# A change to a kernel

A Trainium2 kernel in raw Bass. Each change is traced through the code before it is run; then its result is given, and at the end why.

## The inputs

From the reference program:

~~~python
kernel_name = 'mk_audio_tower_d1_tok_audfeat512_r4_4256e5'
~~~

The reference program's inputs, by name, type and shape:

~~~text
x: float32 [128, 250, 21]
L0_tok_W: float32 [128, 336]
L0_tok_b: float32 [128]
L0_attn_B: float32 [128, 64]
L0_attn_Ct: float32 [128, 64]
L0_attn_D: float32 [128]
L0_attn_log_step: float32 [128]
L0_attn_p: complex64 [64]
L0_attn_q: complex64 [64]
L0_attn_lam: complex64 [64]
L0_ffn_Wq: float32 [128, 512]
L0_ffn_Wgate: float32 [128, 4]
L0_ffn_Wk: float32 [128, 512]
L0_ffn_Wv: float32 [128, 512]
L0_ffn_Wb: float32 [128, 8]
L0_ffn_Wa: float32 [128, 8]
L0_ffn_A_log: float32 [8]
L0_ffn_dt_bias: float32 [8]
L0_ffn_Wg: float32 [128, 512]
L0_ffn_o_norm_weight: float32 [64]
L0_ffn_Wo: float32 [512, 128]
~~~

## The kernel

This version passes the check below. Parts that the changes do not touch are left out, as marked.

~~~python
from contextlib import ExitStack
import numpy as np
import concourse.bass as bass
from concourse import mybir
ALU = mybir.AluOpType
ACT = mybir.ActivationFunctionType
AX = mybir.AxisListType
F32 = mybir.dt.float32
B = 128
T = 31
TP = 32
D = 128
NF = 21
STEPS = 250
KP = 4 * NF
NQ = 64
E = 4
H = 8
DK = 64
NC = H // 2
NS = 64
G = 4
NG = 8
DD = 4
ND = D // DD
SERIES = 8
def toks(i):
    return range(G * i, min(G * i + G, T))
# ... lines 29 to 64 left out
def pack(parts):
    at, n = {}, 0
    for k, v in parts.items():
        at[k] = (n, v.shape[1])
        n += v.shape[1]
    return at, np.ascontiguousarray(np.concatenate(list(parts.values()), axis=1))
def build(nc, xT, early, early_at, late, late_at, out):
    ctx = ExitStack()
    with ctx:
        def sb(name, shape):
            return ctx.enter_context(nc.sbuf_tensor(name, shape, F32))
        def sem(name):
            return ctx.enter_context(nc.semaphore(name))
        SY, SC = T * T, T * TP
        HEAD = E * (SY + SC)
# ... lines 80 to 82 left out
        vbuf = sb("vbuf", [128, 4096])
# ... lines 84 to 88 left out
        sq = sb("sq", [128, 4, 512])
# ... lines 90 to 99 left out
        nrm = sb("nrm", [128, 2, T])
        qnb = sb("qnb", [128, 2, TP])
        qn = sb("qn", [128, 2, TP])
        def late_(name, rows=128):
            a, n = late_at[name]
            return keep[0:rows, a:a + n]
        wproj = [late_("w%d" % i) for i in range(4)]
        wo = late_("wo").rearrange("p (c d) -> p c d", c=NC)
        AC = [(arena[:, n * HEAD:n * HEAD + E * SY].rearrange("p (e t s) -> p e t s", e=E, t=T),
               arena[:, n * HEAD + E * SY:(n + 1) * HEAD].rearrange("p (e t s) -> p e t s", e=E, t=T)) for n in range(2)]
        diag = [arena[:, n * HEAD:n * HEAD + E * SY].rearrange("p (e x) -> p e x", e=E)[:, :, 0:SY:T + 1] for n in range(2)]
        KQ = kqs[:, 0:2 * 32 * 2 * T].rearrange("p (r n x) -> p r n x", r=2, n=32)
        S1 = s1[:].rearrange("p (h b x) -> p h b x", h=2, b=TP)
        V = vbuf[:].rearrange("p (b c) -> p b c", b=TP)
        RS = vbuf[:].rearrange("p (j n) -> p j n", j=4)
        GT = gbuf[:].rearrange("p (j b t) -> p j b t", j=4, b=TP)
        GX = gbuf[:].rearrange("p (j n) -> p j n", j=4)
        KQB = kqct[:, 0:2 * T * TP].rearrange("p (x s) -> p x s", x=2 * T)
        kdiag = kqct[:, 0:T * (TP + 1):TP + 1]
        CT = kqct[:, 2 * T * TP:].rearrange("p (h b t) -> p h b t", h=2, b=TP)
        xs = arena[0:KP, 0:NQ * B].rearrange("p (q b) -> p q b", q=NQ)
# ... lines 121 to 123 left out
        def tenant(n):
            used[0] += n
            assert used[0] <= 2 * HEAD
            return arena[:, used[0] - n:used[0]]
        first = tenant(early.shape[1])
        def early_(name, rows=128):
            a, n = early_at[name]
            return first[0:rows, a:a + n]
# ... lines 132 to 141 left out
        Z = kqs[:, 0:T * D].rearrange("p (l d) -> p l d", l=T)
        RB = s1[:, 0:T * D].rearrange("p (l d) -> p l d", l=T)
        RC = vbuf[:, 0:T * D].rearrange("p (l d) -> p l d", l=T)
        RBC = gbuf[:, 0:T * D].rearrange("p (l d) -> p l d", l=T)
        toep = kqct[:, 0:ND * DD * T].rearrange("p (g c t) -> p g c t", g=ND, c=DD)
        ut = kqs[:].rearrange("p (g b) -> p g b", g=ND)
        rts = vbuf[:, 0:20 * TP].rearrange("p (c b) -> p c b", c=20)
        rt = vbuf[:, 640:640 + 20 * TP].rearrange("p (c t) -> p c t", c=20)
        scr = [vbuf[:, 1280 + 256 * n:1536 + 256 * n].rearrange("p (h t) -> p h t", h=H) for n in range(8)]
        cmp = vbuf[:, 3328:3840].rearrange("p (e f t) -> p e f t", e=E, f=E)
        psum = ctx.enter_context(nc.psum_tensor("psum", [128, 8, 512], F32))
        PA, PB, CP = (0, 1), (2, 3), 4
        early_in, late_in, out_done = sem("early_in"), sem("late_in"), sem("out_done")
        x_in = [sem("x_in%d" % n) for n in range(4)]
        step_done, z_done, zsq_done, den_done, ri_done = (sem(n) for n in ("step_done", "z_done", "zsq_done", "den_done", "ri_done"))
        rb_done, rc_done, rbc_done, wk_done = (sem(n) for n in ("rb_done", "rc_done", "rbc_done", "wk_done"))
        roots_done, at_done, atT_done, att_done = (sem(n) for n in ("roots_done", "at_done", "atT_done", "att_done"))
        taps_done, kt_done, shift_done, toep_done = (sem(n) for n in ("taps_done", "kt_done", "shift_done", "toep_done"))
        tok_done, tok_taken, var_done, sd_done, u_done = (sem(n) for n in ("tok_done", "tok_taken", "var_done", "sd_done", "u_done"))
        uT_done, uT_taken, conv_done, conv_taken = (sem(n) for n in ("uT_done", "uT_taken", "conv_done", "conv_taken"))
        hn_done, hnT_done, hnT_taken, pads_zero = (sem(n) for n in ("hn_done", "hnT_done", "hnT_taken", "pads_zero"))
        route_done, route_taken, pre_done, exp_done, routed = (sem(n) for n in ("route_done", "route_taken", "pre_done", "exp_done", "routed"))
        qk_done, qk_taken, sq_q, norm_done, norm_taken = (sem(n) for n in ("qk_done", "qk_taken", "sq_q", "norm_done", "norm_taken"))
        score_done, score_taken, kqb_done, nin_done, nrm_done = (sem(n) for n in ("score_done", "score_taken", "kqb_done", "nin_done", "nrm_done"))
        first_decay, prep_done, solved, summed, ct_done = (sem(n) for n in ("first_decay", "prep_done", "solved", "summed", "ct_done"))
        v_done, v_taken, g_done, g_taken = (sem(n) for n in ("v_done", "v_taken", "g_done", "g_taken"))
        core_done, core_sq, core_gated, ms_done, ms_taken = (sem(n) for n in ("core_done", "core_sq", "core_gated", "ms_done", "ms_taken"))
        rs_done, x_done, wo_ready, wo_done, h_done = (sem(n) for n in ("rs_done", "x_done", "wo_ready", "wo_done", "h_done"))
# ... lines 170 to 172 left out
        def groups():
            for a in range(0, T, 8):
                yield a, min(a + 8, T)
        def scale(tt, link):
            both = KQB[:, :, 0:T]
            rows = nrm[:].rearrange("p a t -> p (a t)").rearrange("p (x o) -> p x o", o=1).broadcast_to([128, 2 * T, T])
            cols = nrm[:, 0:1, :].broadcast_to([128, 2 * T, T])
            link(tt(both, both, rows, ALU.mult))
            link(tt(both, both, cols, ALU.mult))
        def products(tt, link, n):
            A, C = AC[n % 2]
            for a, z in groups():
                q = KQB[:, T + a:T + z, 0:z].rearrange("p (o t) s -> p o t s", o=1).broadcast_to([128, E, z - a, z])
                k = KQB[:, a:z, 0:z].rearrange("p (o t) s -> p o t s", o=1).broadcast_to([128, E, z - a, z])
                link(tt(C[:, :, a:z, 0:z], A[:, :, a:z, 0:z], q, ALU.mult))
                last = tt(A[:, :, a:z, 0:z], A[:, :, a:z, 0:z], k, ALU.mult)
                if z < T:
                    link(last)
            return last
        def total(tt, link, n):
            C = AC[n % 2][1]
# ... lines 194 to 203 left out
        def _(sp):
            rows = xT[0:62 * KP, :].rearrange("(q p) b -> p q b", p=KP)
            last = (STEPS - 1) * NF
            sp.dma_start(first, early).then_inc(early_in, 16)
            for n in range(3):
                sp.dma_start(xs[:, 16 * n:16 * n + 16, :], rows[:, 16 * n:16 * n + 16, :]).then_inc(x_in[n], 16)
            sp.dma_start(xs[:, 48:62, :], rows[:, 48:62, :]).then_inc(x_in[3], 16)
            sp.dma_start(xs[0:2 * NF, 62, :], xT[62 * KP:62 * KP + 2 * NF, :]).then_inc(x_in[3], 16)
            for q, p in ((62, 2), (62, 3), (63, 0), (63, 1), (63, 2), (63, 3)):
                sp.dma_start(xs[p * NF:(p + 1) * NF, q, :], xT[last:last + NF, :]).then_inc(x_in[3], 16)
            sp.dma_start(keep[:], late).then_inc(late_in, 16)
            for i in range(NG):
                sp.wait_ge(h_done, NG * (NC - 1) + i + 1)
                a, z = toks(i)[0], toks(i)[-1] + 1
                sp.dma_start(out[:, a:z, :], h[:, a:z, :]).then_inc(out_done, 16)
            sp.wait_ge(out_done, 16 * NG)
        @block.tensor
        def _(pe):
            mm = nc.tensor.matmul
            def den(i):
                if i == 0:
                    pe.wait_ge(early_in, 16)
                pe.wait_ge(zsq_done, i + 1)
                if i >= 2:
                    pe.wait_ge(ri_done, i - 1)
                a, n = toks(i)[0], len(toks(i))
                mm(psum[:, PB[i % 2], 0:n * D], early_("pair"), RB[:, a:a + n, :].rearrange("p l d -> p (l d)"),
                   start=True, stop=True).then_inc(den_done, 1)
            def tok(i):
                if i % 2 == 0:
                    pe.wait_ge(x_in[i // 2], 16 if i < 6 else 16 * 8)
                elif i < 7:
                    pe.wait_ge(x_in[i // 2 + 1], 16 if i < 5 else 16 * 8)
                if i >= 2:
                    pe.wait_ge(tok_taken, i - 1)
# ... lines 239 to 260 left out
            pe.wait_ge(at_done, 1)
            nc.tensor.transpose(psum[0:2 * T, CP + 1, 0:D], atc, early_("eye")).then_inc(atT_done, 1)
            pe.wait_ge(att_done, 1)
            mm(psum[0:T, CP + 1, D:2 * D], early_("dft", 2 * T), att[0:2 * T, :], start=True, stop=True).then_inc(taps_done, 1)
            def uT(i):
                if i == 0:
# ... lines 267 to 310 left out
            for b in range(TP):
                last = mm(psum[:, PB[b // 16], (b % 16) * 20:(b % 16) * 20 + 20], hnT[:, b].rearrange("p j t -> p (j t)"),
                          late_("wr"), start=True, stop=True, skip_group_check=True)
            last.then_inc(route_done, 1)
            def scores(c):
                if c == 0:
                    pe.wait_ge(route_taken, 2)
                elif c == 1:
                    pe.wait_ge(g_taken, 8)
                elif c == 2:
                    pe.wait_ge(qk_taken, 32)
                else:
                    pe.wait_ge(g_taken, 16)
                    pe.wait_ge(ms_taken, 8 * (c - 2))
                for g in range(5):
                    if g < 4:
                        for i in range(2):
                            for w in range(2):
                                n = 16 * c + 4 * g + 2 * i + w
                                if g or i:
                                    pe.wait_ge(qk_taken, n - 1)
                                b = 8 * g + 4 * i
                                mm(psum[:, PA[w], :], wproj[1 - w][:, c * 128:(c + 1) * 128],
                                   hnT[:, b:b + 4].rearrange("p b j t -> p (b j t)"), start=True, stop=True).then_inc(qk_done, 1)
                    if g:
                        n = 4 * c + g - 1
                        pe.wait_ge(sq_q, n + 1)
                        if g == 1 and c:
                            pe.wait_ge(norm_taken, c)
                            if c >= 2:
                                pe.wait_ge(core_gated, 2 * (c - 2))
                                pe.wait_ge(core_sq, 8 * (c - 2))
                        for i in range(8):
                            b = 8 * (g - 1) + i
                            k = 2 * ((g - 1) % 2) + i // 4
                            last = mm(psum[:, CP, 2 * b:2 * b + 2], sq[:, k, (i % 4) * 128:(i % 4 + 1) * 128],
                                      late_("head2"), start=True, stop=True, skip_group_check=True)
                        last.then_inc(norm_done, 1)
                        pe.wait_ge(qk_taken, 4 * (n + 1))
                        if g > 1:
                            pe.wait_ge(score_taken, n)
                        for i in range(8):
                            for j in range(4):
                                for hh in range(2):
                                    x = KQ[64 * hh:64 * hh + 64, (g - 1) % 2, 4 * i + j, :]
                                    last = mm(psum[32 * j:32 * j + 32, PB[hh], i * 2 * T:(i + 1) * 2 * T], x[:, 0:TP], x,
                                              start=True, stop=True, tile_position=(64 * hh, 32 * j), skip_group_check=True)
                        last.then_inc(score_done, 1)
            def values_gate(c):
                if c:
                    pe.wait_ge(h_done, NG * c)
                else:
                    pe.wait_ge(qk_taken, 16)
                for i in range(8):
                    if i:
                        pe.wait_ge(v_taken, 8 * c + i)
                    for m in range(4):
                        last = mm(psum[:, PA[0], m * 128:(m + 1) * 128], hnT[:, 4 * i + m].rearrange("p j t -> p (j t)"),
                                  wproj[2][:, c * 128:(c + 1) * 128], start=True, stop=True, skip_group_check=True)
                    last.then_inc(v_done, 1)
                    if i:
                        pe.wait_ge(g_taken, 8 * c + i)
                    mm(psum[:, PA[1], :], wproj[3][:, c * 128:(c + 1) * 128],
                       hnT[:, 4 * i:4 * i + 4].rearrange("p b j t -> p (b j t)"), start=True, stop=True).then_inc(g_done, 1)
            def core(c):
                pe.wait_ge(ct_done, 2 * c + 2)
                pe.wait_ge(v_taken, 8 * c + 8)
                pe.wait_ge(norm_taken, min(c + 3, NC))
                for r in range(2):
                    if r or c:
                        pe.wait_ge(core_gated, 2 * c + r)
                        pe.wait_ge(core_sq, 4 * (2 * c + r))
                    for i in range(16):
                        b = 16 * r + i
                        for hh in range(2):
                            for j in range(4):
                                last = mm(psum[64 * hh:64 * hh + 64, CP + j, i * TP:(i + 1) * TP],
                                          V[32 * j:32 * j + 32, b, 64 * hh:64 * hh + 64], CT[32 * j:32 * j + 32, hh, b, :],
                                          start=True, stop=True, tile_position=(32 * j, 64 * hh), skip_group_check=True)
                    last.then_inc(core_done, 1)
                pe.wait_ge(score_taken, 4 * min(c + 3, NC))
                for i in range(8):
                    pe.wait_ge(core_sq, 8 * c + i + 1)
                    if i >= 2:
                        pe.wait_ge(ms_taken, 8 * c + i - 1)
                    mm(psum[:, PB[i % 2], :], late_("headsum"), sq[:, i % 4, :], start=True, stop=True).then_inc(ms_done, 1)
                pe.wait_ge(x_done, 2 * c + 2)
                pe.wait_ge(wo_ready, 1)
                pe.wait_ge(qk_taken, 16 * min(c + 3, NC))
                pe.wait_ge(g_taken, 8 * c + 8)
                for i in range(NG):
                    if i >= 2:
                        pe.wait_ge(h_done, NG * c + i - 1)
                    for m, t in enumerate(toks(i)):
                        last = mm(psum[:, PA[i % 2], m * D:(m + 1) * D], GT[:, :, :, t].rearrange("p j b -> p (j b)"),
                                  wo[:, c, :], start=True, stop=True, skip_group_check=True)
                    last.then_inc(wo_done, 1)
            scores(0)
            values_gate(0)
            scores(1)
            scores(2)
            core(0)
            values_gate(1)
            scores(3)
            core(1)
            values_gate(2)
            core(2)
            values_gate(3)
            core(3)
        @block.scalar
        def _(act):
            steps = [0]
            def link(ins):
                steps[0] += 1
                ins.then_inc(act_step, 1)
                act.wait_ge(act_step, steps[0])
            f = nc.scalar.activation
            def log_and_exp():
                nc.scalar.preload_act_table_set("natural_log_exp_and_others")
            log_and_exp()
            act.wait_ge(early_in, 16)
            f(step, early_("lstep_row"), ACT.Exp).then_inc(step_done, 1)
            f(ws[:, 7:8], early_("lstep_col"), ACT.Exp).then_inc(step_done, 1)
            for i in range(NG):
                a, n = toks(i)[0], len(toks(i))
                act.wait_ge(z_done, i + 1)
                f(RB[:, a:a + n, :], Z[:, a:a + n, :], ACT.Square).then_inc(zsq_done, 1)
            def ln_root(k, i):
                a, z = toks(i)[0], toks(i)[-1] + 1
                act.wait_ge(var_done, NG * k + i + 1)
                link(f(lnv[:, a:z], ln2[:, a:z, 1], ACT.Ln, bias=early_("eps")))
                f(lnr[:, a:z], lnv[:, a:z], ACT.Exp, scale=-0.5).then_inc(sd_done, 1)
            def ln_apply(k, i, done):
                act.wait_ge(lnm_done, NG * k + i + 1)
                for t in toks(i)[2:]:
                    o = u[:, t, :] if k else u1[:, :, t, :]
                    x = h[:, t, :] if k else h[:, t, :].rearrange("p (g c) -> p g c", c=DD)
                    last = f(o, x, ACT.Identity, scale=lnr[:, t:t + 1], bias=lnm[:, t:t + 1])
                last.then_inc(done, 1)
            def inverse(i):
                a, n = toks(i)[0], len(toks(i))
                act.wait_ge(den_done, i + 1)
                r = RC[:, a:a + n, :]
                link(f(r, psum[:, PB[i % 2], 0:n * D].rearrange("p (l d) -> p l d", l=n), ACT.Ln))
                f(r, r, ACT.Exp, scale=-1.0).then_inc(rinv_done, 1)
            inverse(0)
            inverse(1)
# ... lines 458 to 464 left out
            for i in range(NG):
# ... lines 466 to 468 left out
                f(ut[0:DD * T, 4 * i:4 * i + 4, :], psum[0:DD * T, PB[i % 2], :].rearrange("p (g b) -> p g b", g=4),
                  ACT.Copy).then_inc(uT_taken, 1)
            for i in range(NG):
                ln_root(1, i)
# ... lines 473 to 475 left out
            for i in range(NG):
                a, n = toks(i)[0], len(toks(i))
                act.wait_ge(hnT_done, i + 1)
                f(hnT[:, :, :, a:a + n].rearrange("p b j t -> p t j b"),
                  psum[:, PA[i % 2], 0:n * D].rearrange("p (t j b) -> p t j b", t=n, j=4), ACT.Copy).then_inc(hnT_taken, 1)
            act.wait_ge(route_done, 1)
            for k in range(2):
                f(rts[:, :, 16 * k:16 * k + 16].rearrange("p c b -> p b c"),
                  psum[:, PB[k], 0:320].rearrange("p (b c) -> p b c", b=16), ACT.Copy).then_inc(route_taken, 1)
            act.wait_ge(pre_done, 1)
            f(scr[0][:, 0:4, :], scr[0][:, 0:4, :], ACT.Exp).then_inc(exp_done, 1)
            f(scr[1], rt[:, 4:12, :], ACT.Exp, scale=-1.0).then_inc(exp_done, 1)
            f(scr[2], scr[2], ACT.Exp).then_inc(exp_done, 1)
            f(late_("alog"), late_("alog"), ACT.Exp).then_inc(exp_done, 1)
            act.wait_ge(pre_done, 2)
            f(decay[:], decay[:], ACT.Exp).then_inc(exp_done, 1)
            def scores(c):
                for g in range(5):
                    if g < 4:
                        n = 4 * c + g
                        if n >= 2:
                            act.wait_ge(score_done, n - 1)
                            act.wait_ge(norm_done, n - 1)
                        for i in range(2):
                            for w in range(2):
                                act.wait_ge(qk_done, 4 * n + 2 * i + w + 1)
                                f(KQ[:, g % 2, 16 * i:16 * i + 16, w * T:(w + 1) * T],
                                  psum[:, PA[w], :].rearrange("p (n t) -> p n t", t=TP)[:, :, 0:T], ACT.Silu).then_inc(qk_taken, 1)
                            act.wait_ge(qk_taken, 4 * n + 2 * i + 2)
                            if n == 0:
                                act.wait_ge(pads_zero, 1)
                            if g == 0 and c >= 3 and i == 0:
                                act.wait_ge(ms_done, 8 * (c - 2))
                            last = f(sq[:, 2 * (g % 2) + i, :].rearrange("p (n t) -> p n t", t=TP)[:, :, 0:T],
                                     KQ[:, g % 2, 16 * i:16 * i + 16, T:2 * T], ACT.Square)
                        last.then_inc(sq_q, 1)
                    if g:
                        n = 4 * c + g - 1
                        if g == 1 and c:
                            act.wait_ge(kqb_done, 2 * c)
                        act.wait_ge(score_done, n + 1)
                        f(S1[:, :, 8 * (g - 1):8 * g, :].rearrange("p h b x -> p h (b x)"),
                          psum[:, PB[0]:PB[0] + 2, 0:16 * T], ACT.Copy).then_inc(score_taken, 1)
                if c:
                    act.wait_ge(kqb_done, 2 * c)
                f(qnb[:], psum[:, CP, 0:64].rearrange("p (b h) -> p h b", h=2), ACT.Copy).then_inc(norm_taken, 1)
            def norms(n):
                act.wait_ge(nin_done, n + 1)
                if n:
                    act.wait_ge(prep_done, n)
                log_and_exp()
                link(f(nin[:], nin[:], ACT.Ln))
                f(nrm[:], nin[:], ACT.Exp, scale=-0.5).then_inc(nrm_done, 1)
            def values_gate(c):
                if c == 0:
                    act.wait_ge(routed, 1)
                if c:
                    act.wait_ge(x_done, 2 * c)
                    act.wait_ge(wo_done, NG * c)
                for i in range(8):
                    act.wait_ge(v_done, 8 * c + i + 1)
                    f(V[:, 4 * i:4 * i + 4, :].rearrange("p b c -> p (b c)"), psum[:, PA[0], :], ACT.Silu).then_inc(v_taken, 1)
                    act.wait_ge(g_done, 8 * c + i + 1)
                    f(GT[:, :, 4 * i:4 * i + 4, :].rearrange("p j b t -> p b j t"),
                      psum[:, PA[1], :].rearrange("p (b j t) -> p b j t", b=4, j=4), ACT.Silu).then_inc(g_taken, 1)
            def core(c):
                def square(i):
                    act.wait_ge(core_done, 2 * c + i // 4 + 1)
                    if i >= 4:
                        act.wait_ge(ms_done, 8 * c + i - 3)
                    f(sq[:, i % 4, :], psum[:, CP + i % 4, :], ACT.Square).then_inc(core_sq, 1)
                def log_ms(i):
                    act.wait_ge(ms_done, 8 * c + i + 1)
                    act.wait_ge(core_done, 2 * c + 2)
                    f(RS[:, i % 4, 512 * (i // 4):512 * (i // 4) + 512], psum[:, PB[i % 2], :], ACT.Ln,
                      scale=1.0 / DK, bias=late_("eps")).then_inc(ms_taken, 1)
                def inverse_rms(r):
                    act.wait_ge(ms_taken, 8 * c + 4 * r + 4)
                    t = RS[:, :, 512 * r:512 * r + 512]
                    f(t, t, ACT.Exp, scale=-0.5).then_inc(rs_done, 1)
                act.wait_ge(norm_done, 4 * min(c + 3, NC))
                log_and_exp()
                for i in range(4):
                    square(i)
                for i in range(4):
                    log_ms(i)
                    square(4 + i)
                inverse_rms(0)
                for i in range(4, 8):
                    log_ms(i)
                inverse_rms(1)
            scores(0)
            norms(0)
            values_gate(0)
            norms(1)
            scores(1)
            norms(2)
            norms(3)
            scores(2)
            norms(4)
            core(0)
            values_gate(1)
            norms(5)
            scores(3)
            norms(6)
            core(1)
            values_gate(2)
            norms(7)
            core(2)
            values_gate(3)
            core(3)
        @block.gpsimd
        def _(pool):
            steps = [0]
            def link(ins):
                steps[0] += 1
                ins.then_inc(pool_step, 1)
                pool.wait_ge(pool_step, steps[0])
            tt = nc.gpsimd.tensor_tensor
            for i in range(NG):
                a, n = toks(i)[0], len(toks(i))
                bt, ct = (early_(k).rearrange("p (o d) -> p o d", o=1).broadcast_to([128, n, D]) for k in ("bt", "ct"))
                pool.wait_ge(ri_done, i + 1)
                tt(RC[:, a:a + n, :], Z[:, a:a + n, :], ct, ALU.mult).then_inc(rc_done, 1)
                pool.wait_ge(rc_done, i + 1)
                tt(RBC[:, a:a + n, :], RC[:, a:a + n, :], bt, ALU.mult).then_inc(rbc_done, 1)
            nc.gpsimd.memset(hnT[:, :, :, T:TP], 0.0).then_inc(pads_zero, 1)
            pool.wait_ge(hnT_taken, NG)
            link(nc.gpsimd.memset(arena[:], 0.0))
            def prepare(n):
                A = AC[n % 2][0]
                if n == 0:
                    pool.wait_ge(routed, 1)
                if n >= 2:
                    pool.wait_ge(solved, n - 1)
                link(nc.gpsimd.tensor_copy(diag[n % 2], betas[:, n, :, 0:T]))
                for t in range(1, T):
                    last = tt(A[:, :, t, 0:t], A[:, :, t - 1, 0:t],
                              decay[:, n, :, t:t + 1].broadcast_to([128, E, t]), ALU.mult)
                    if n or t < T - 1:
                        link(last)
                if n == 0:
                    last.then_inc(first_decay, 1)
                    return
                pool.wait_ge(nrm_done, n + 1)
                pool.wait_ge(kqb_done, n + 1)
                scale(tt, link)
                if n >= 2:
                    pool.wait_ge(ct_done, n - 1)
                products(tt, link, n).then_inc(prep_done, 1)
            prepare(0)
            prepare(1)
            for n in range(H - 1):
                pool.wait_ge(solved, n + 1)
                total(tt, link, n).then_inc(summed, 1)
                if n + 2 < H:
                    prepare(n + 2)
        @block.vector
        def _(dve):
            steps = [0]
            def link(ins):
                steps[0] += 1
                ins.then_inc(dve_step, 1)
                dve.wait_ge(dve_step, steps[0])
            tt, ts, stt = nc.vector.tensor_tensor, nc.vector.tensor_scalar, nc.vector.scalar_tensor_tensor
            def over_l(x, n):
                return x.rearrange("p (o d) -> p o d", o=1).broadcast_to([128, n, D])
# ... lines 643 to 671 left out
            def resolvent(i):
                a, n = toks(i)[0], len(toks(i))
                r, w, zz = RC[:, a:a + n, :], RBC[:, a:a + n, :], Z[:, a:a + n, :]
                dve.wait_ge(rinv_done, i + 1)
                link(tt(w, psum[:, PB[i % 2], 0:n * D].rearrange("p (l d) -> p l d", l=n), r, ALU.mult))
                link(stt(r, w, -2.0, r, ALU.add, ALU.mult))
                tt(zz, zz, r, ALU.mult).then_inc(ri_done, 1)
                dve.wait_ge(ri_done, i + 1)
                tt(RB[:, a:a + n, :], zz, over_l(early_("bt"), n), ALU.mult).then_inc(rb_done, 1)
            def ln_stats(k, i):
                for t in toks(i):
                    last = nc.vector.bn_stats(ln6[:, t, :], h[:, t, :])
                link(last)
                for t in toks(i):
                    last = nc.vector.bn_aggr(ln2[:, t, :], ln6[:, t, :])
                last.then_inc(var_done, 1)
# ... lines 688 to 696 left out
            def embed(i):
                a, n = toks(i)[0], len(toks(i))
                dve.wait_ge(tok_done, i + 1)
                tt(h[:, a:a + n, :], psum[:, PA[i % 2], 0:n * D].rearrange("p (t d) -> p t d", t=n), over_l(brow, n),
                   ALU.add).then_inc(tok_taken, 1)
                dve.wait_ge(tok_taken, i + 1)
# ... lines 703 to 714 left out
            K = [kk[:, :, k] for k in range(8)]
# ... lines 716 to 740 left out
            dve.wait_ge(atT_done, 1)
            nc.vector.tensor_copy(att[0:2 * T, :], psum[0:2 * T, CP + 1, 0:D]).then_inc(att_done, 1)
            dve.wait_ge(taps_done, 1)
            link(nc.vector.tensor_copy(kt[0:T, :], psum[0:T, CP + 1, D:2 * D]))
# ... lines 745 to 752 left out
            for i in range(NG):
                dve.wait_ge(conv_done, i + 1)
                hv = h[:, :, 16 * i:16 * i + 16].rearrange("p t c -> p c t")
                tt(hv, hv, psum[:, CP + i % 2, 0:16 * T].rearrange("p (c t) -> p c t", c=16), ALU.add).then_inc(conv_taken, 1)
            dve.wait_ge(conv_taken, NG)
            for i in range(NG):
# ... lines 759 to 762 left out
            dve.wait_ge(late_in, 16)
            ts(wo[:], wo[:], late_("ow"), None, ALU.mult).then_inc(wo_ready, 1)
            dve.wait_ge(route_taken, 2)
            link(nc.vector.transpose(rt.rearrange("p c t -> p (c t)"), rts.rearrange("p c b -> p (c b)")))
# ... lines 767 to 771 left out
            link(tt(scr[4], rt[:, 12:20, :], dt, ALU.add))
            stt(scr[2], scr[4], -1.0, scr[4], ALU.mult, ALU.min).then_inc(pre_done, 1)
            for e in range(E):
                me = lg[:, e:e + 1, :]
# ... lines 776 to 808 left out
            dve.wait_ge(exp_done, 5)
            nc.vector.memset(CT[:, :, :, T:TP], 0.0).then_inc(routed, 1)
            def take_scores(n):
                c, hh = n // 2, n % 2
                dve.wait_ge(score_taken, 4 * c + 4)
                if n:
                    dve.wait_ge(prep_done, n)
                link(nc.vector.transpose(KQB, S1[:, hh].rearrange("p b x -> p x b")))
                if hh == 0:
                    dve.wait_ge(norm_taken, c + 1)
                    link(nc.vector.transpose(qn[:].rearrange("p h t -> p (h t)"), qnb[:].rearrange("p h b -> p (h b)")))
                if n:
                    dve.wait_ge(nrm_done, n)
                ts(nin[:, 0, :], kdiag, 1e-6, None, ALU.add).then_inc(kqb_done, 1)
                ts(nin[:, 1, :], qn[:, hh, 0:T], 1e-6, 64.0, ALU.add, ALU.mult).then_inc(nin_done, 1)
            def solve(n, r0, r1):
                A, C = AC[n % 2]
                if n and r0 == T - 1:
                    dve.wait_ge(solved, n)
                for r in range(r0, r1, -1):
                    m = T - r
                    p = prod[:, 0:E * m * r].rearrange("p (e t s) -> p e t s", e=E, t=m)
                    link(tt(p, C[:, :, r:T, r:r + 1].broadcast_to([128, E, m, r]),
                            A[:, :, r:r + 1, 0:r].broadcast_to([128, E, m, r]), ALU.mult))
                    last = tt(C[:, :, r:T, 0:r], C[:, :, r:T, 0:r], p, ALU.subtract)
                    if r > 1:
                        link(last)
                    else:
                        last.then_inc(solved, 1)
            def turn(n):
                dve.wait_ge(summed, n + 1)
                if n >= 2 and n % 2 == 0:
                    dve.wait_ge(core_done, n)
                nc.vector.transpose(CT[:, n % 2, :, 0:T].rearrange("p b t -> p t b"), AC[n % 2][1][:, 0]).then_inc(ct_done, 1)
            def gate(c, r):
                dve.wait_ge(core_sq, 8 * c + 4 * r + 4)
                dve.wait_ge(g_taken, 8 * c + 8)
                x = GX[:, :, 512 * r:512 * r + 512]
                tt(x, psum[:, CP:CP + 4, :], x, ALU.mult).then_inc(core_gated, 1)
            def normalise(c):
                for r in range(2):
                    dve.wait_ge(rs_done, 2 * c + r + 1)
                    dve.wait_ge(core_gated, 2 * c + r + 1)
                    x = GX[:, :, 512 * r:512 * r + 512]
                    tt(x, x, RS[:, :, 512 * r:512 * r + 512], ALU.mult).then_inc(x_done, 1)
            def residual(c):
                for i in range(NG):
                    a, n = toks(i)[0], len(toks(i))
                    dve.wait_ge(wo_done, NG * c + i + 1)
                    tt(h[:, a:a + n, :], h[:, a:a + n, :], psum[:, PA[i % 2], 0:n * D].rearrange("p (t d) -> p t d", t=n),
                       ALU.add).then_inc(h_done, 1)
            beside = {(n, 0): [(turn, n - 1)] for n in range(1, H)}
            for c in (0, 1):
                beside[2 * c + 3, 0] = [(gate, c, 0)]
                beside[2 * c + 3, 1] = [(gate, c, 1), (turn, 2 * c + 2)]
                beside[2 * c + 3, 2] = [(normalise, c)]
                beside[2 * c + 3, 3] = [(residual, c)]
            beside[6, 1] = [(gate, 2, 0)]
            beside[6, 2] = [(gate, 2, 1)]
            beside[7, 0].append((normalise, 2))
            beside[7, 1] = [(residual, 2)]
            quarters = (T - 1, 23, 17, 11, 0)
            take_scores(0)
            dve.wait_ge(nrm_done, 1)
            dve.wait_ge(kqb_done, 1)
            scale(tt, link)
            dve.wait_ge(first_decay, 1)
            products(tt, link, 0).then_inc(prep_done, 1)
            for n in range(H):
                if n + 1 < H:
                    take_scores(n + 1)
                dve.wait_ge(prep_done, n + 1)
                for k in range(4):
                    solve(n, quarters[k], quarters[k + 1])
                    for what, *args in beside.get((n, k), ()):
                        what(*args)
            dve.wait_ge(solved, H)
            total(tt, link, H - 1).then_inc(summed, 1)
            turn(H - 1)
            gate(NC - 1, 0)
            gate(NC - 1, 1)
            normalise(NC - 1)
            residual(NC - 1)
def kernel(**inputs):
    import concourse.bacc as bacc
    from concourse.bass_utils import run_bass_kernel_spmd
    a = {k: np.asarray(v) for k, v in inputs.items()}
    def row(v):
        return np.broadcast_to(v.reshape(1, -1), (128, v.size))
    def twice(v):
        return np.concatenate([v, v], axis=0)
    def parts(v):
        return np.ascontiguousarray(v).view(np.float32).reshape(NS, 2)
    tables = shape_constants()
    xT = np.ascontiguousarray(a["x"].transpose(1, 2, 0).reshape(STEPS * NF, B))
    tokW = np.zeros((128, 4 * D), np.float32)
    tokW[:KP] = a["L0_tok_W"].reshape(D, NF, 16).transpose(2, 1, 0).reshape(4, KP, D).transpose(1, 0, 2).reshape(KP, 4 * D)
    lam, p, q = (parts(a["L0_attn_" + k]) for k in ("lam", "p", "q"))
    pq = np.concatenate([np.concatenate([lam[:, 0:1], lam[:, 1:2]], axis=0), twice(p), twice(q)], axis=1)
    early_at, early = pack({
        "tokW": tokW, "tokb": row(a["L0_tok_b"]), "bt": twice(a["L0_attn_B"].T), "ct": twice(a["L0_attn_Ct"].T),
        "lstep_row": row(a["L0_attn_log_step"]), "lstep_col": a["L0_attn_log_step"].reshape(128, 1),
        "dskip": row(a["L0_attn_D"]), "pq": pq, "eps": np.full((128, 1), 1e-5, np.float32),
        **{k: tables[k] for k in ("eye", "pair", "tan2", "tan1", "sel", "dft", "shift", "same")}})
    late_at, late = pack({
        "w0": a["L0_ffn_Wq"], "w1": a["L0_ffn_Wk"], "w2": a["L0_ffn_Wv"], "w3": a["L0_ffn_Wg"],
        "wr": np.concatenate([a["L0_ffn_Wgate"], a["L0_ffn_Wb"], a["L0_ffn_Wa"]], axis=1),
        "wo": a["L0_ffn_Wo"].reshape(NC, 128, D).transpose(1, 0, 2).reshape(128, NC * D),
        "alog": row(a["L0_ffn_A_log"]), "dtb": row(a["L0_ffn_dt_bias"]), "ow": twice(a["L0_ffn_o_norm_weight"].reshape(64, 1)),
        "eps": np.full((128, 1), 1e-5, np.float32), "headsum": tables["headsum"], "head2": tables["head2"]})
    nc = bacc.Bacc("TRN2", target_bir_lowering=False, num_devices=1)
    arrays = {"in_xT_dram": xT, "in_early_dram": early, "in_late_dram": late}
    args = [nc.dram_tensor(k, v.shape, F32, kind="ExternalInput").ap() for k, v in arrays.items()]
    out = nc.dram_tensor("out_0_dram", (B, T, D), F32, kind="ExternalOutput").ap()
    build(nc, args[0], args[1], early_at, args[2], late_at, out)
    r = run_bass_kernel_spmd(nc, [arrays], core_ids=[0])
    return r.results[0]["out_0_dram"]
~~~

## The check

Each version is built for the chip and then run in the instruction-level simulator with its race detector on. The run must end, and the outputs must be finite and agree with the reference within bounds. A version can fail by a data race, a semaphore race, a deadlock, NaN or inf, wrong values, a read of memory that it has not written, or a refusal by the build. The simulator fills memory that was never written with NaN and refuses most reads of bytes that still belong to an earlier tile. The race detector takes semaphore waits and drains, with what follows from them, as order. Queue order serves between TensorE's matmuls and transposes, except in the row-tile case below; on another engine it does not order a compute instruction's write after an earlier compute instruction's read, whatever the distance. It also counts as data races, when nothing orders them, two engines on one PSUM bank and 32-partition quadrant, reads included; two matmuls from different row tiles of one tiling mode into one bank and quadrant; and two Pool instructions in which different Q7 cores both read or both write the same 16 partitions, the cores being counted from each operand's start partition. A wait on an engine's compute instruction covers its earlier compute instructions. Most reads of SBUF or PSUM bytes last written under another tensor's name are refused, padding included.

## Change 1, to the kernel above

~~~diff
--- before.py
+++ after.py
@@ -111,7 +111,7 @@
         KQ = kqs[:, 0:2 * 32 * 2 * T].rearrange("p (r n x) -> p r n x", r=2, n=32)
         S1 = s1[:].rearrange("p (h b x) -> p h b x", h=2, b=TP)
         V = vbuf[:].rearrange("p (b c) -> p b c", b=TP)
-        RS = vbuf[:].rearrange("p (j n) -> p j n", j=4)
+        RS = vbuf[:].rearrange("p (r j n) -> p r j n", r=2, j=4)
         GT = gbuf[:].rearrange("p (j b t) -> p j b t", j=4, b=TP)
         GX = gbuf[:].rearrange("p (j n) -> p j n", j=4)
         KQB = kqct[:, 0:2 * T * TP].rearrange("p (x s) -> p x s", x=2 * T)
@@ -151,6 +151,12 @@
         cmp = vbuf[:, 3328:3840].rearrange("p (e f t) -> p e f t", e=E, f=E)
         psum = ctx.enter_context(nc.psum_tensor("psum", [128, 8, 512], F32))
         PA, PB, CP = (0, 1), (2, 3), 4
+        def core_banks(c, r):
+            return 0 if c == NC - 1 and r else CP
+        def sums_bank(c, i):
+            return CP + i % 2 if c == NC - 1 else PB[i % 2]
+        def wo_bank(c, i):
+            return CP + 2 + i % 2 if c == NC - 1 else PA[i % 2]
         early_in, late_in, out_done = sem("early_in"), sem("late_in"), sem("out_done")
         x_in = [sem("x_in%d" % n) for n in range(4)]
         step_done, z_done, zsq_done, den_done, ri_done = (sem(n) for n in ("step_done", "z_done", "zsq_done", "den_done", "ri_done"))
@@ -321,7 +327,8 @@
                     pe.wait_ge(qk_taken, 32)
                 else:
                     pe.wait_ge(g_taken, 16)
-                    pe.wait_ge(ms_taken, 8 * (c - 2))
+                if c >= 2:
+                    pe.wait_ge(ms_taken, 8 * (c - 2) + 4)
                 for g in range(5):
                     if g < 4:
                         for i in range(2):
@@ -335,19 +342,15 @@
                     if g:
                         n = 4 * c + g - 1
                         pe.wait_ge(sq_q, n + 1)
-                        if g == 1 and c:
-                            pe.wait_ge(norm_taken, c)
-                            if c >= 2:
-                                pe.wait_ge(core_gated, 2 * (c - 2))
-                                pe.wait_ge(core_sq, 8 * (c - 2))
+                        if n:
+                            pe.wait_ge(norm_taken, n)
                         for i in range(8):
-                            b = 8 * (g - 1) + i
                             k = 2 * ((g - 1) % 2) + i // 4
-                            last = mm(psum[:, CP, 2 * b:2 * b + 2], sq[:, k, (i % 4) * 128:(i % 4 + 1) * 128],
+                            last = mm(psum[:, PB[0], 16 * T + 2 * i:16 * T + 2 * i + 2], sq[:, k, (i % 4) * 128:(i % 4 + 1) * 128],
                                       late_("head2"), start=True, stop=True, skip_group_check=True)
                         last.then_inc(norm_done, 1)
                         pe.wait_ge(qk_taken, 4 * (n + 1))
-                        if g > 1:
+                        if n:
                             pe.wait_ge(score_taken, n)
                         for i in range(8):
                             for j in range(4):
@@ -372,28 +375,47 @@
                         pe.wait_ge(g_taken, 8 * c + i)
                     mm(psum[:, PA[1], :], wproj[3][:, c * 128:(c + 1) * 128],
                        hnT[:, 4 * i:4 * i + 4].rearrange("p b j t -> p (b j t)"), start=True, stop=True).then_inc(g_done, 1)
-            def core(c):
-                pe.wait_ge(ct_done, 2 * c + 2)
+            def core(c, r, heads=(0, 1)):
+                last_chunk = c == NC - 1
+                if last_chunk:
+                    if r:
+                        pe.wait_ge(g_taken, 8 * NC)
+                        pe.wait_ge(v_taken, 8 * NC)
+                        pe.wait_ge(ms_taken, 8 * c)
+                    else:
+                        pe.wait_ge(core_gated, 2 * c)
+                        pe.wait_ge(core_sq, 8 * c)
+                elif r or c:
+                    pe.wait_ge(core_gated, 2 * c + r)
+                    pe.wait_ge(core_sq, 4 * (2 * c + r))
                 pe.wait_ge(v_taken, 8 * c + 8)
-                pe.wait_ge(norm_taken, min(c + 3, NC))
-                for r in range(2):
-                    if r or c:
-                        pe.wait_ge(core_gated, 2 * c + r)
-                        pe.wait_ge(core_sq, 4 * (2 * c + r))
-                    for i in range(16):
-                        b = 16 * r + i
-                        for hh in range(2):
+                for hh in heads:
+                    pe.wait_ge(ct_done, 2 * c + hh + 1)
+                for i in range(16):
+                    b = 16 * r + i
+                    for hh in heads:
+                        for o in (64 * hh, 64 * hh + 32):
                             for j in range(4):
-                                last = mm(psum[64 * hh:64 * hh + 64, CP + j, i * TP:(i + 1) * TP],
-                                          V[32 * j:32 * j + 32, b, 64 * hh:64 * hh + 64], CT[32 * j:32 * j + 32, hh, b, :],
-                                          start=True, stop=True, tile_position=(32 * j, 64 * hh), skip_group_check=True)
+                                last = mm(psum[o:o + 32, core_banks(c, r) + j, i * TP:(i + 1) * TP],
+                                          V[32 * j:32 * j + 32, b, o:o + 32], CT[32 * j:32 * j + 32, hh, b, :],
+                                          start=True, stop=True, tile_position=(32 * j, o), skip_group_check=True)
+                if heads[-1] == 1:
                     last.then_inc(core_done, 1)
-                pe.wait_ge(score_taken, 4 * min(c + 3, NC))
-                for i in range(8):
+            def sums(c, r):
+                if c == NC - 1:
+                    pe.wait_ge(core_gated, 2 * c + 1)
+                elif r == 0:
+                    pe.wait_ge(score_taken, 4 * min(c + 2, NC))
+                    pe.wait_ge(norm_taken, 4 * min(c + 2, NC))
+                else:
+                    pe.wait_ge(score_taken, 4 * min(c + 3, NC))
+                    pe.wait_ge(norm_taken, 4 * min(c + 3, NC))
+                for i in range(4 * r, 4 * r + 4):
                     pe.wait_ge(core_sq, 8 * c + i + 1)
                     if i >= 2:
                         pe.wait_ge(ms_taken, 8 * c + i - 1)
-                    mm(psum[:, PB[i % 2], :], late_("headsum"), sq[:, i % 4, :], start=True, stop=True).then_inc(ms_done, 1)
+                    mm(psum[:, sums_bank(c, i), :], late_("headsum"), sq[:, i % 4, :], start=True, stop=True).then_inc(ms_done, 1)
+            def project(c):
                 pe.wait_ge(x_done, 2 * c + 2)
                 pe.wait_ge(wo_ready, 1)
                 pe.wait_ge(qk_taken, 16 * min(c + 3, NC))
@@ -402,21 +424,27 @@
                     if i >= 2:
                         pe.wait_ge(h_done, NG * c + i - 1)
                     for m, t in enumerate(toks(i)):
-                        last = mm(psum[:, PA[i % 2], m * D:(m + 1) * D], GT[:, :, :, t].rearrange("p j b -> p (j b)"),
+                        last = mm(psum[:, wo_bank(c, i), m * D:(m + 1) * D], GT[:, :, :, t].rearrange("p j b -> p (j b)"),
                                   wo[:, c, :], start=True, stop=True, skip_group_check=True)
                     last.then_inc(wo_done, 1)
             scores(0)
             values_gate(0)
             scores(1)
-            scores(2)
-            core(0)
-            values_gate(1)
-            scores(3)
-            core(1)
-            values_gate(2)
-            core(2)
-            values_gate(3)
-            core(3)
+            for c in range(NC - 1):
+                core(c, 0)
+                sums(c, 0)
+                if c + 2 < NC:
+                    scores(c + 2)
+                core(c, 1)
+                sums(c, 1)
+                project(c)
+                values_gate(c + 1)
+            for hh in range(2):
+                for r in range(2):
+                    core(NC - 1, r, (hh,))
+            sums(NC - 1, 0)
+            sums(NC - 1, 1)
+            project(NC - 1)
         @block.scalar
         def _(act):
             steps = [0]
@@ -504,8 +532,8 @@
                             act.wait_ge(qk_taken, 4 * n + 2 * i + 2)
                             if n == 0:
                                 act.wait_ge(pads_zero, 1)
-                            if g == 0 and c >= 3 and i == 0:
-                                act.wait_ge(ms_done, 8 * (c - 2))
+                            if g == 0 and c >= 2 and i == 0:
+                                act.wait_ge(ms_done, 8 * (c - 2) + 4)
                             last = f(sq[:, 2 * (g % 2) + i, :].rearrange("p (n t) -> p n t", t=TP)[:, :, 0:T],
                                      KQ[:, g % 2, 16 * i:16 * i + 16, T:2 * T], ACT.Square)
                         last.then_inc(sq_q, 1)
@@ -514,11 +542,11 @@
                         if g == 1 and c:
                             act.wait_ge(kqb_done, 2 * c)
                         act.wait_ge(score_done, n + 1)
+                        act.wait_ge(norm_done, n + 1)
+                        f(qnb[:, :, 8 * (g - 1):8 * g], psum[:, PB[0], 16 * T:16 * T + 16].rearrange("p (b h) -> p h b", h=2),
+                          ACT.Copy).then_inc(norm_taken, 1)
                         f(S1[:, :, 8 * (g - 1):8 * g, :].rearrange("p h b x -> p h (b x)"),
                           psum[:, PB[0]:PB[0] + 2, 0:16 * T], ACT.Copy).then_inc(score_taken, 1)
-                if c:
-                    act.wait_ge(kqb_done, 2 * c)
-                f(qnb[:], psum[:, CP, 0:64].rearrange("p (b h) -> p h b", h=2), ACT.Copy).then_inc(norm_taken, 1)
             def norms(n):
                 act.wait_ge(nin_done, n + 1)
                 if n:
@@ -538,52 +566,37 @@
                     act.wait_ge(g_done, 8 * c + i + 1)
                     f(GT[:, :, 4 * i:4 * i + 4, :].rearrange("p j b t -> p b j t"),
                       psum[:, PA[1], :].rearrange("p (b j t) -> p b j t", b=4, j=4), ACT.Silu).then_inc(g_taken, 1)
-            def core(c):
-                def square(i):
-                    act.wait_ge(core_done, 2 * c + i // 4 + 1)
-                    if i >= 4:
+            def core(c, r):
+                tiles = range(4 * r, 4 * r + 4)
+                if c < NC - 1:
+                    act.wait_ge(norm_done, 4 * min(c + 2 + r, NC))
+                log_and_exp()
+                act.wait_ge(core_done, 2 * c + r + 1)
+                for i in tiles:
+                    if i >= 4 or c:
                         act.wait_ge(ms_done, 8 * c + i - 3)
-                    f(sq[:, i % 4, :], psum[:, CP + i % 4, :], ACT.Square).then_inc(core_sq, 1)
-                def log_ms(i):
+                    f(sq[:, i % 4, :], psum[:, core_banks(c, r) + i % 4, :], ACT.Square).then_inc(core_sq, 1)
+                for i in tiles:
                     act.wait_ge(ms_done, 8 * c + i + 1)
-                    act.wait_ge(core_done, 2 * c + 2)
-                    f(RS[:, i % 4, 512 * (i // 4):512 * (i // 4) + 512], psum[:, PB[i % 2], :], ACT.Ln,
-                      scale=1.0 / DK, bias=late_("eps")).then_inc(ms_taken, 1)
-                def inverse_rms(r):
-                    act.wait_ge(ms_taken, 8 * c + 4 * r + 4)
-                    t = RS[:, :, 512 * r:512 * r + 512]
-                    f(t, t, ACT.Exp, scale=-0.5).then_inc(rs_done, 1)
-                act.wait_ge(norm_done, 4 * min(c + 3, NC))
-                log_and_exp()
-                for i in range(4):
-                    square(i)
-                for i in range(4):
-                    log_ms(i)
-                    square(4 + i)
-                inverse_rms(0)
-                for i in range(4, 8):
-                    log_ms(i)
-                inverse_rms(1)
+                    f(RS[:, r, i % 4, :], psum[:, sums_bank(c, i), :], ACT.Ln, scale=1.0 / DK, bias=late_("eps")).then_inc(ms_taken, 1)
+                act.wait_ge(ms_taken, 8 * c + 4 * r + 4)
+                f(RS[:, r], RS[:, r], ACT.Exp, scale=-0.5).then_inc(rs_done, 1)
             scores(0)
             norms(0)
             values_gate(0)
             norms(1)
             scores(1)
             norms(2)
-            norms(3)
-            scores(2)
-            norms(4)
-            core(0)
-            values_gate(1)
-            norms(5)
-            scores(3)
-            norms(6)
-            core(1)
-            values_gate(2)
-            norms(7)
-            core(2)
-            values_gate(3)
-            core(3)
+            for c in range(NC - 1):
+                norms(2 * c + 3)
+                core(c, 0)
+                if c + 2 < NC:
+                    scores(c + 2)
+                    norms(2 * c + 4)
+                core(c, 1)
+                values_gate(c + 1)
+            core(NC - 1, 0)
+            core(NC - 1, 1)
         @block.gpsimd
         def _(pool):
             steps = [0]
@@ -815,7 +828,7 @@
                     dve.wait_ge(prep_done, n)
                 link(nc.vector.transpose(KQB, S1[:, hh].rearrange("p b x -> p x b")))
                 if hh == 0:
-                    dve.wait_ge(norm_taken, c + 1)
+                    dve.wait_ge(norm_taken, 4 * c + 4)
                     link(nc.vector.transpose(qn[:].rearrange("p h t -> p (h t)"), qnb[:].rearrange("p h b -> p (h b)")))
                 if n:
                     dve.wait_ge(nrm_done, n)
@@ -844,28 +857,35 @@
                 dve.wait_ge(core_sq, 8 * c + 4 * r + 4)
                 dve.wait_ge(g_taken, 8 * c + 8)
                 x = GX[:, :, 512 * r:512 * r + 512]
-                tt(x, psum[:, CP:CP + 4, :], x, ALU.mult).then_inc(core_gated, 1)
-            def normalise(c):
-                for r in range(2):
-                    dve.wait_ge(rs_done, 2 * c + r + 1)
-                    dve.wait_ge(core_gated, 2 * c + r + 1)
-                    x = GX[:, :, 512 * r:512 * r + 512]
-                    tt(x, x, RS[:, :, 512 * r:512 * r + 512], ALU.mult).then_inc(x_done, 1)
+                tt(x, psum[:, core_banks(c, r):core_banks(c, r) + 4, :], x, ALU.mult).then_inc(core_gated, 1)
+            def normalise(c, r):
+                dve.wait_ge(rs_done, 2 * c + r + 1)
+                dve.wait_ge(core_gated, 2 * c + r + 1)
+                x = GX[:, :, 512 * r:512 * r + 512]
+                tt(x, x, RS[:, r], ALU.mult).then_inc(x_done, 1)
             def residual(c):
                 for i in range(NG):
                     a, n = toks(i)[0], len(toks(i))
                     dve.wait_ge(wo_done, NG * c + i + 1)
-                    tt(h[:, a:a + n, :], h[:, a:a + n, :], psum[:, PA[i % 2], 0:n * D].rearrange("p (t d) -> p t d", t=n),
+                    tt(h[:, a:a + n, :], h[:, a:a + n, :], psum[:, wo_bank(c, i), 0:n * D].rearrange("p (t d) -> p t d", t=n),
                        ALU.add).then_inc(h_done, 1)
-            beside = {(n, 0): [(turn, n - 1)] for n in range(1, H)}
-            for c in (0, 1):
-                beside[2 * c + 3, 0] = [(gate, c, 0)]
-                beside[2 * c + 3, 1] = [(gate, c, 1), (turn, 2 * c + 2)]
-                beside[2 * c + 3, 2] = [(normalise, c)]
-                beside[2 * c + 3, 3] = [(residual, c)]
+            beside = {}
+            for n in range(1, H):
+                if n % 2 == 0:
+                    beside[n, 0] = [(take_scores, n + 1), (turn, n - 1)]
+                elif n + 1 < H:
+                    beside[n, 1] = [(take_scores, n + 1)]
+            for c in range(NC - 2):
+                beside[2 * c + 2, 2] = [(gate, c, 0)]
+                beside[2 * c + 2, 3] = [(normalise, c, 0)]
+                beside[2 * c + 3, 2] = [(gate, c, 1), (turn, 2 * c + 2)]
+                beside[2 * c + 3, 3] = [(normalise, c, 1)]
+                beside[2 * c + 4, 0] += [(residual, c)]
+            beside[1, 0] = [(turn, 0)]
             beside[6, 1] = [(gate, 2, 0)]
-            beside[6, 2] = [(gate, 2, 1)]
-            beside[7, 0].append((normalise, 2))
+            beside[6, 2] = [(normalise, 2, 0)]
+            beside[6, 3] = [(gate, 2, 1)]
+            beside[7, 0] = [(turn, 6), (normalise, 2, 1)]
             beside[7, 1] = [(residual, 2)]
             quarters = (T - 1, 23, 17, 11, 0)
             take_scores(0)
@@ -874,9 +894,8 @@
             scale(tt, link)
             dve.wait_ge(first_decay, 1)
             products(tt, link, 0).then_inc(prep_done, 1)
+            take_scores(1)
             for n in range(H):
-                if n + 1 < H:
-                    take_scores(n + 1)
                 dve.wait_ge(prep_done, n + 1)
                 for k in range(4):
                     solve(n, quarters[k], quarters[k + 1])
@@ -887,7 +906,8 @@
             turn(H - 1)
             gate(NC - 1, 0)
             gate(NC - 1, 1)
-            normalise(NC - 1)
+            normalise(NC - 1, 0)
+            normalise(NC - 1, 1)
             residual(NC - 1)
 def kernel(**inputs):
     import concourse.bacc as bacc
~~~

### Trace

1. Hunks in order.
 - `RS`: the view of `vbuf` becomes `(r j n)`, with r the outer half.
 - `core_banks`, `sums_bank`, `wo_bank`: new bank choices for chunk 3.
 - PE `scores`: the gate becomes `ms_taken >= 8*(c-2)+4`. The norm matmuls move from bank CP (4) to bank PB[0] (2), columns 496 to 511. `norm_taken` is now counted per group. The waits on `core_gated` and `core_sq` go.
 - PE `core`: split by r and heads, with 32x32 tiles. `sums` and `project` are separate.
 - PE order: `scores(c+2)` sits between the two halves of `core(c)`.
 - ACT `scores`: the `qnb` copy is per group, before the S1 copy.
 - ACT `core(c, r)` and its order are changed.
 - DVE: `norm_taken >= 4c+4`, `normalise(c, r)`, and a new `beside` table.

2. `RS`, space and shape. 2·4·512 = 4096 fills `vbuf`. `RS[:, 0]` covers columns 0 to 2047, which as V is b = 0 to 15. Those are the b that `core(c, 0)` reads (`b = 16 * r + i`). ACT writes RS only after `act.wait_ge(ms_done, ...)`, and the sums matmuls follow that core on PE. Half r=1 of V, columns 2048 to 4095, stays whole for `core(c, 1)`. In `tt(x, x, RS[:, r], ...)` all three operands are [128, 4, 512], so the shapes agree.

3. Row tiles in `core`. The output is `psum[o:o+32, core_banks(c, r) + j, ...]` with `tile_position=(32*j, o)`. Row tile j meets only bank base + j, so no two row tiles share a bank. The operands start at partition 32j and the output at o, which agrees with the tile position as the Trainium skill's TensorE page asks. The output has 32 rows because the stationary operand is `V[..., o:o+32]`. This is legal.

4. Bounds of the norm output. 16·T = 496, and the last slice is 510:512, so the output ends exactly at the bank's end. Every matmul there and in the scores has `start=True, stop=True`. Cleared written-bits therefore cannot spoil an accumulation.

5. Who else is in bank 2 during `scores`? On ACT, in iteration g, the order is: Silu and Square of group g, then, for group g-1, the `qnb` copy (`norm_taken`), then the S1 copy of `psum[:, PB[0]:PB[0] + 2, 0:16 * T]` (`score_taken`). On PE, iteration g issues the projections of group g, then `pe.wait_ge(sq_q, n + 1)` and `if n: pe.wait_ge(norm_taken, n)`, then the norm matmuls into bank 2. Only after those come `qk_taken` and `pe.wait_ge(score_taken, n)`. The question is whether the norm matmuls of group n can run beside the S1 read of group n-1.

6. First trip, c=0, g=1, n=0: bank 2 was last read by the route copies. `scores(0)` opens with `pe.wait_ge(route_taken, 2)`, which covers them.

7. Middle trip, g=2, n=1. S1 copy 0 lies in ACT iteration 1. On PE the projections of group 2 number 8 to 11, and the last one waits `qk_taken >= 10`. The tenth `qk_taken` is a Silu in ACT iteration 2, issued after S1 copy 0, and a wait on an engine's compute instruction covers its earlier compute instructions. So this trip is ordered. For g=3, n=2, the last wait is `qk_taken >= 14`, a Silu of ACT iteration 3, after S1 copy 1. This trip is ordered too.

8. Last trip, g=4, n=3. `if g < 4` is false, so there is no projection and no new `qk_taken` wait before the norm matmuls. S1 copy 2 lies at the end of ACT iteration 3. What PE has waited for by then:
 - `qk_taken >= 14`, which is ACT iteration 3, before its copies;
 - `sq_q >= 4`, the second Square of iteration 3, also before the copies;
 - `norm_taken >= 3`, the `qnb` copy of group 2, directly before S1 copy 2.
 None of these covers S1 copy 2, whose mark is `score_taken` 3. PE waits for 3 only at `pe.wait_ge(score_taken, n)`, after the eight norm matmuls. `qk_taken >= 16` also follows them.

9. Is there an order the other way, with S1 copy 2 held until after or kept off the bank? ACT iteration 3 waits `score_done >= 3` and `norm_done >= 3`, both from PE iteration 3. It does not wait for `norm_done` 4, and PE does not wait for the copy. The `qnb` copy's completion releases PE while ACT goes on to the S1 read of banks 2 and 3. The norm matmuls write [128, 2] outputs into bank 2 over all four quadrants. The columns differ (496 to 511 against 0 to 495), but the PSUM page of the Trainium skill says a pair on one bank and quadrant collides at disjoint columns as well. This is an unordered ACT read against a PE write on bank 2. It recurs in every `scores(c)`.

10. Does anything stop the run earlier? In `scores(0)`, PE at n=1 needs `norm_taken` 1, which ACT iteration 1 gives after `score_done` 1 and `norm_done` 1, both from PE iteration 1. ACT iteration 2 needs `score_done >= 1`, which is met. No cycle forms up to n=3.

11. The later order, briefly. ACT `norms(3)` needs `take_scores(3)`, now in `beside[2, 0]`, behind `score_taken >= 8` and `prep_done >= 3`. Pool's `prepare(2)` needs `solved >= 1` and `nrm_done >= 3`, both earlier. `turn(1)` then raises `ct_done` to 2 for PE `core(0, 0)`. `gate(0, 0)` at (2, 2) needs `core_sq` 4, and `take_scores(4)` at (3, 1) needs `score_taken` 12 from `scores(2)`, which waits only for `ms_taken >= 4`. That part runs on.

12. The dictionary: `beside[2*c+4, 0] +=` meets keys (4, 0) and (6, 0), both set by the loop for even n. It builds.

13. Chunk 3, banks 0 to 3 for r=1: PE waits `g_taken` 32, `v_taken` 32 and `ms_taken` 24, which free PA and PB. The h readers of PA are covered by `values_gate(3)`'s `h_done`. No earlier fault arises here.

14. Weighing: the only fault found is the missing `score_taken` order before the norm matmuls of each chunk's fourth group. It follows from the waits alone, on every schedule, and comes first at c=0, n=3, before any of the restructured core code. The forecast is a data race by PSUM bank conflict on bank 2.

Verdict before the run: it fails with a data race (chance of passing: 4 in 100).

### Result

The version failed with a data race.

~~~text
PsumBankConflict: PSUM bank conflict (core 0): PE WRITE(psum) and the earlier Activation READ(psum) both use PSUM bank 2, partitions 0-31, and nothing orders them: the earlier instruction is Activation instruction #141 and engine PE is only synchronized with Activation instructions through #140.
Prior Instruction I-4794 : ACT Activation out=[dt.float32@s1_set+992:[[3968, 128], [1984, 2], [1, 496]]] in=[dt.float32@psum_set+1024:[[4096, 128], [512, 2], [1, 496]], 0, 1, 0] func=ActivationFunctionType.Copy  update:S[score_taken]++1
Current Instruction I-861 :  PE Matmult wait:S[norm_taken]>=3 out=[dt.float32@psum_set+1520:[[4096, 128], [1, 2]]] in=[dt.float32@keep_set+2726:[[2728, 128], [1, 2]], dt.float32@sq_set+1024:[[2048, 128], [1, 128]]] start_tensor_calc=True stop_tensor_calc=True tile_size=(128, 128) tile_position=(0, 0) 
~~~

## Trying a fix

Step 8 found this. The Matmult waiting norm_taken>=3 writes bank 2 at psum offset 1520, column 496. I-4794, Activation #141, is S1 copy 2; the wait covers only #140. The repair is to have PE wait for score_taken, incremented after both of ACT's copies, before its norm matmuls.

~~~diff
--- before.py
+++ after.py
@@ -344,5 +344,5 @@
                         pe.wait_ge(sq_q, n + 1)
                         if n:
-                            pe.wait_ge(norm_taken, n)
+                            pe.wait_ge(score_taken, n)
                         for i in range(8):
                             k = 2 * ((g - 1) % 2) + i // 4
~~~

ACT issues the S1 copy after the qnb copy, so score_taken n covers both reads of bank 2, across chunk boundaries as well. S1 copy n-1 needs only PE work already issued and, at a chunk's first group, an earlier kqb_done, so no cycle should form. The later wait becomes redundant. The main risk is a hidden fault in the restructured cores, chunk 3 banks or DVE order; a recount of their waits found none. Chance of passing: 86 in 100.

The patched version passed the check.

The pass shows that the check finds no second fault behind the first; the patched version was not run on a chip. The patch cures the fault. It gives up norm matmuls beside the previous S1 copy, an overlap that shared bank 2 forbids, and leaves the later `score_taken` wait redundant. The forecast's "needs only PE work already issued" is too narrow: S1 copy 0 also follows `act.wait_ge(pads_zero, 1)`, a Pool increment, though `sq_q` 1 already covers it. The printed code shows no other place to mend.

## Why change 1 failed

The deciding rule is bank × quadrant, from the check and the PSUM page of the Trainium skill, which measured TensorE writes against ScalarE reads colliding at disjoint columns. Before the change the norm outputs were in bank 4. The score matmuls in bank 2 waited for `score_taken`, or, at a later chunk's first group, for a `norm_taken` raised after the previous chunk's last S1 copy.

On a chip. A chip would be harmed whenever the two overlap: error 1004 and wrong read data. That is not run here.

The trace in hindsight. The forecast was right. Steps 8 and 9 decided it, and both hold. The counts in step 7 hold too: projections 8 to 11 wait up to `qk_taken` 10, and 12 to 15 up to 14.

One detail of step 11 is false: `scores(2)` does not wait only for `ms_taken >= 4`. On PE it also opens with `pe.wait_ge(qk_taken, 32)`, and on ACT the copies of its first group wait for `kqb_done` 4. Both come from earlier work, so the step's conclusion stands.

Steps 2 to 4 and 11 to 13 agree with the pass of the patched version, which keeps all the lines they treat. Step 10 rests on the `norm_taken` wait that the patch replaces, so the pass does not test it, but its counts follow from the printed waits.

To carry over. When an output is moved into spare columns of a PSUM bank that another engine uses, check that the write is ordered against every access by another engine to that bank and quadrant, not only against those to its own columns. Run the last trip by hand, where waits from skipped work disappear.
